# A change to a kernel

A Trainium2 kernel in raw Bass. Each change is traced through the code before it is run; then its result is given, and at the end why.

## The inputs

From the reference program:

~~~python
kernel_name = 'mk_gnn_preln_d4_gnn_r16_48b6d7'
~~~

The reference program's inputs, by name, type and shape:

~~~text
x: float32 [6250, 128]
src: int32 [106250]
dst: int32 [106250]
edge_weight: float32 [106250]
L0_gnn_reaction_features: float32 [3125, 128]
L0_gnn_W: float32 [2, 128, 128]
L0_gnn_att: float32 [2, 256]
L0_gnn_bias: float32 [2, 128]
L0_gnn_gamma: float32 [2, 128]
L0_gnn_beta: float32 [2, 128]
L1_gnn_mW1: float32 [256, 128]
L1_gnn_mb1: float32 [128]
L1_gnn_mW2: float32 [128, 128]
L1_gnn_mb2: float32 [128]
L1_gnn_uW1: float32 [256, 128]
L1_gnn_ub1: float32 [128]
L1_gnn_uW2: float32 [128, 128]
L1_gnn_ub2: float32 [128]
L2_gnn_W_src: float32 [128, 128]
L2_gnn_b_src: float32 [128]
L2_gnn_W_dst: float32 [128, 128]
L2_gnn_b_dst: float32 [128]
L2_gnn_W1a: float32 [128, 128]
L2_gnn_W1b: float32 [128, 128]
L2_gnn_b1: float32 [128]
L2_gnn_W2: float32 [128, 128]
L2_gnn_b2: float32 [128]
L2_gnn_W3: float32 [128, 128]
L2_gnn_b3: float32 [128]
L2_gnn_ln_g: float32 [128]
L2_gnn_ln_b: float32 [128]
L2_gnn_Wg1a: float32 [128, 128]
L2_gnn_Wg1b: float32 [128, 128]
L2_gnn_bg1: float32 [128]
L2_gnn_Wg2: float32 [128, 1]
L2_gnn_bg2: float32 [1]
L2_gnn_W_out: float32 [128, 128]
L2_gnn_b_out: float32 [128]
L3_gnn_W1: float32 [128, 128]
L3_gnn_a_src1: float32 [4, 32]
L3_gnn_a_dst1: float32 [4, 32]
L3_gnn_b1: float32 [128]
L3_gnn_W2: float32 [128, 128]
L3_gnn_a_src2: float32 [4, 32]
L3_gnn_a_dst2: float32 [4, 32]
L3_gnn_b2: float32 [128]
~~~

## The kernel

This version passes the check below. Parts that the changes do not touch are left out, as marked.

~~~python
from collections import namedtuple
from contextlib import ExitStack
import numpy as np
import concourse.bass as bass
from concourse import mybir
F32 = mybir.dt.float32
I32 = mybir.dt.int32
BF16 = mybir.dt.bfloat16
ALU = mybir.AluOpType
ACT = mybir.ActivationFunctionType
AX = mybir.AxisListType
N = 6250
K = 106250
D = 128
RF = 3125
NB = 49
# ... lines 17 to 28 left out
U = 8
BIG = 1e30
TINY = 1e-37
EPS = 1e-5
# ... lines 33 to 35 left out
NO = NG // 2
# ... lines 37 to 65 left out
def turn(j, u, lag, n=NG, unroll=U):
# ... lines 67 to 69 left out
def sweep(late, body, n=NG, unroll=U):
# ... lines 71 to 75 left out
def build(nc, a, out):
    ctx = ExitStack()
    dram = lambda n, s, d=F32: nc.dram_tensor(n, s, d, kind="Internal").ap()
    sb = lambda n, s, d=F32: ctx.enter_context(nc.sbuf_tensor(n, s, d))
    sem = lambda n: ctx.enter_context(nc.semaphore(n))
    with ctx:
# ... lines 82 to 86 left out
        X = sb("X", [128, NB, D])
        H = sb("H", [128, NB, D])
        ACC = sb("ACC", [128, NB, 133])
# ... lines 90 to 95 left out
        WT = sb("WT", [128, 1400])
        WK = sb("WK", [128, 8704])
# ... lines 98 to 100 left out
        accf = ACC[:, :, :].rearrange("p b d -> p (b d)")
# ... lines 102 to 115 left out
        s_own = {"ve": sem("own_ve"), "po": sem("own_po"), "ac": sem("own_ac")}
        own_at = {"ve": 0, "po": 0, "ac": 0}
        def own(eng, name, ins):
            own_at[name] += 1
            ins.then_inc(s_own[name], 1)
            eng.wait_ge(s_own[name], own_at[name])
# ... lines 122 to 125 left out
        def rep(v, n):
            return v.unsqueeze(1).broadcast_to([128, n, v.shape[1]])
# ... lines 128 to 141 left out
        S = Signals(*(sem("p_" + n) for n in NAMES))
        s_ring = [sem(f"ring{r}") for r in range(8)]
        OB = [t[:, 784 * i:784 * i + 784].bitcast(BF16) for t, n in
              ((flat(X[:, :, :]), 8), (flat(ACC[:, :, :]), 8), (flat(H[:, :, :]), 8), (WK[:, 0:1568], 2)) for i in range(n)]
# ... lines 146 to 148 left out
        OHL = [WK[:, 1568 + 2048 * i:3616 + 2048 * i].rearrange("p (t n) -> p t n", n=128) for i in range(2)]
# ... lines 150 to 235 left out
                own(ve, "ve", ve.tensor_scalar(ti, key, 7, None, ALU.arith_shift_right))
                own(ve, "ve", ve.tensor_copy(blkb[o], ti))
                own(ve, "ve", ve.tensor_scalar(ti, key, 127, None, ALU.bitwise_and))
                own(ve, "ve", ve.tensor_copy(tf, ti))
                own(ve, "ve", ve.tensor_copy(words[:, 2 * o, :], oth))
                own(ve, "ve", ve.scalar_tensor_tensor(tf, words[:, 2 * o, :], 128.0, tf, ALU.mult, ALU.add))
                own(ve, "ve", ve.tensor_scalar(words[:, 2 * o, :], tf, 1.0, None, ALU.add))
# ... lines 243 to 258 left out
        def tables_ve(ve, o):
# ... lines 260 to 262 left out
            ve.tensor_reduce(n, bt(tot), AX.X, ALU.add).then_inc(s_n, 1)
            tots, sums = V[0:CH, 0:CW], V[0:CH, CW:2 * CW]
            own(ve, "ve", ve.tensor_copy(tots.rearrange("p (b t) -> p b t", t=TC), bt(tot)))
            own(ve, "ve", ve.tensor_tensor_scan(sums, mask[0:CH, :], tots, 0.0, ALU.mult, ALU.add))
            ve.tensor_tensor(bt(tsum), sums.rearrange("p (b t) -> p b t", t=TC), bt(tot), ALU.subtract)
            ve.wait_ge(s_below, o + 1)
            own(ve, "ve", ve.tensor_scalar(cti, cnt, 255.0, None, ALU.add))
            own(ve, "ve", ve.tensor_scalar(pdi, cti, 8, 8, ALU.arith_shift_right, ALU.arith_shift_left))
            own(ve, "ve", ve.tensor_copy(pad, pdi))
            own(ve, "ve", ve.tensor_tensor_scan(cum, one49[0:CH, :], pad, 0.0, ALU.mult, ALU.add))
            own(ve, "ve", ve.tensor_tensor(base, cum, pad, ALU.subtract))
            own(ve, "ve", ve.tensor_tensor(pli, base, pre, ALU.add))
            ve.tensor_scalar(rwi, pli, 5, None, ALU.arith_shift_right)
            own(ve, "ve", ve.tensor_scalar(fri, pli, SLOTS - 1, None, ALU.bitwise_and))
            own(ve, "ve", ve.tensor_tensor(last_, n, fri, ALU.add))
            ve.tensor_scalar(nz, n, 0.0, None, ALU.is_gt)
            own(ve, "ve", ve.tensor_scalar(lsi, last_, float(SLOTS - 1), None, ALU.add))
            own(ve, "ve", ve.tensor_scalar(tci, lsi, 5, None, ALU.arith_shift_right))
            own(ve, "ve", ve.tensor_tensor(tch, nz, tci, ALU.mult))
            own(ve, "ve", ve.tensor_tensor_scan(cut, one49[0:CH, :], tch, 0.0, ALU.mult, ALU.add))
            ve.tensor_copy(first[:, NB:NB + 1], cut[:, NB - 1:NB])
            own(ve, "ve", ve.tensor_tensor(first[:, 0:NB], cut, tch, ALU.subtract))
            own(ve, "ve", ve.scalar_tensor_tensor(pkb, first[:, 0:NB], float(SLOTS), fri, ALU.mult, ALU.add))
            ve.tensor_tensor(bt(pk), bt(tsum), pkb.unsqueeze(2).broadcast_to([CH, NB, TC]), ALU.add).then_inc(s_pk, 1)
            own(ve, "ve", ve.tensor_tensor(place[:, 0:NB], rwi, first[:, 0:NB], ALU.subtract))
            ve.tensor_copy(step[:, 0:1], place[:, 0:1])
            own(ve, "ve", ve.tensor_tensor(step[:, 1:NB + 1], place[:, 1:NB + 1], place[:, 0:NB], ALU.subtract))
            if o == 1:
                ve.wait_ge(s_pm, NP)
            for h in range(2):
                mb = WK[0:CH, 1568:1568 + 64 * (NB + 1)].rearrange("p (j b) -> p j b", b=NB + 1)
                own(ve, "ve", ve.tensor_tensor(mb, first.unsqueeze(1).broadcast_to([CH, 64, NB + 1]),
                                               iof[0:CH, 64 * h:64 * h + 64].unsqueeze(2).broadcast_to([CH, 64, NB + 1]), ALU.is_le))
                own(ve, "ve", ve.tensor_tensor(mb, mb, step.unsqueeze(1).broadcast_to([CH, 64, NB + 1]), ALU.mult))
                own(ve, "ve", ve.tensor_reduce(rowf[:, 64 * h:64 * h + 64], mb, AX.X, ALU.add))
# ... lines 298 to 329 left out
        def place_ve(ve, o, k):
# ... lines 331 to 336 left out
            ve.tensor_reduce(qf[:, r, :].rearrange("p (c t) -> p c t", c=2), V.rearrange("p (c t b) -> p c t b", c=2, t=TC),
                             AX.X, ALU.add).then_inc(s_q, 1)
            if o == 0:
                mark_ve(ve, 1, k)
            elif k == of_x:
                ve.memset(X[:, NB - 1, :], 0.0).then_inc(s_x0, 1)
            ve.wait_ge(s_q, x + 1)
            own(ve, "ve", ve.tensor_copy(qi[:, r, :], qf[:, r, :]))
            ve.tensor_scalar(ii[:, r, :], qi[:, r, :], SLOTS - 1, None, ALU.bitwise_and)
            own(ve, "ve", ve.tensor_scalar(ji[:, r, :], qi[:, r, :], 5, None, ALU.arith_shift_right))
# ... lines 347 to 349 left out
            own(ve, "ve", ve.tensor_tensor(OHH, iof[:, 0:SLOTS].unsqueeze(1).broadcast_to([128, 16, SLOTS]),
                                           ii[:, r, :].unsqueeze(2).broadcast_to([128, 16, SLOTS]), ALU.is_equal))
# ... lines 352 to 358 left out
        def place_ac(ac):
            for x in range(2 * NP + 1):
                if x < 2 * NP:
# ... lines 362 to 365 left out
                    for t in range(ONACT):
                        last = ac.activation(OHL[r][:, t, :], iof[:, :], ACT.Abs, bias=nj[:, r, t:t + 1])
                    own(ac, "ac", last)
                    ac.activation(OHL[r][:, 0:ONACT, :], OHL[r][:, 0:ONACT, :], ACT.Relu, bias=onec, scale=-1.0).then_inc(s_oha, 1)
# ... lines 370 to 382 left out
                po.wait_ge(s_ev, x + 1)
                for q in range(2):
                    if 2 * k + q >= 1:
                        po.wait_ge(s_sc[o], 16 * (2 * k + q))
                    po.indirect_dma_start(
                        out=recd[o], out_offset=bass.IndirectOffsetOnAxis(ap=ROWI[:, o, 2 * k + q:2 * k + q + 1], axis=0),
                        in_=OUT[x % 4][:, 64 * q:64 * q + 64], in_offset=None, compute_op=ALU.add).then_inc(s_sc[o], 16)
        def credit_po(po):
            for s in (*S, s_kp, s_kt, s_kb, s_kn, s_kh):
                po.drain().then_inc(s, CREDIT)
        def ordered_sp(sp, o):
            sp.wait_ge(s_sc[0], 32 * NP)
            sp.wait_ge(s_sc[1], 32 * NP)
            sp.dma_start(LD[o].rearrange("p (c f) -> p c f", c=8),
                         recd[o][0:PIECES, :].rearrange("(c p k) f -> p c (k f)", p=116, k=4)).then_inc(s_rec[o], 16)
        def blocks_pe(pe, o):
            pe.matmul(PS[0:NB, 0, 480 + o:481 + o], nch[o], ONF[0:CH, 0:1], start=True, stop=True).then_inc(s_cb, 1)
            pe.wait_ge(s_cq, o + 1)
            pe.matmul(PS[0:NB, 0, 490 + o:491 + o], UF[0:NB, 0:NB], cbq[0:NB, o:o + 1], start=True, stop=True).then_inc(s_bq, 1)
            pe.wait_ge(s_bc, o + 1)
            pe.wait_ge(s_ev, 2 * NP)
            pe.matmul(PS[0:1, 4 + o, 0:NT // 2], ONF[0:NB, 0:1], from_, start=True, stop=True).then_inc(s_bl, 1)
        def blocks_ve(ve, o):
            ve.wait_ge(s_cb, o + 1)
            own(ve, "ve", ve.tensor_scalar(cbi[0:NB, o:o + 1], PS[0:NB, 0, 480 + o:481 + o], 255.0, None, ALU.add))
            own(ve, "ve", ve.tensor_scalar(cbi[0:NB, o:o + 1], cbi[0:NB, o:o + 1], 8, None, ALU.arith_shift_right))
            ve.tensor_copy(cbq[0:NB, o:o + 1], cbi[0:NB, o:o + 1]).then_inc(s_cq, 1)
            ve.wait_ge(s_bq, o + 1)
            own(ve, "ve", ve.tensor_copy(bsq[0:NB, o:o + 1], PS[0:NB, 0, 490 + o:491 + o]))
            ve.tensor_scalar(from_, io464[0:NB, :], bsq[0:NB, o:o + 1], None, ALU.is_ge).then_inc(s_bc, 1)
            ve.wait_ge(s_bl, o + 1)
            ve.tensor_scalar(BLK[0:1, o, :], PS[0:1, 4 + o, 0:NT // 2], -1.0, None, ALU.add).then_inc(s_blr, 1)
        def ordered_pe(pe, o):
            if o == 1:
                pe.wait_ge(s_blr, 2)
            pe.wait_ge(s_rec[o], 16)
            for w in range(2):
                for c in range(8):
                    piece = LD[o].rearrange("p (c s w) -> p c s w", c=8, w=2)[:, c, :, w]
                    mm = pe.matmul(PS[:, 4 * o + 2 * w + c // 4, 116 * (c % 4):116 * (c % 4) + 116], piece, ident[0:116, 0:116],
                                   start=True, stop=True)
            mm.then_inc(s_back, 1)
        def ordered_ve(ve, o):
            ve.wait_ge(s_back, o + 1)
            half = lambda v: v.rearrange("p (h t) -> p h t", h=2)
            named, weight = (PS[:, 4 * o + 2 * w:4 * o + 2 * w + 2, 0:NT // 2] for w in (o, 1 - o))
            own(ve, "ve", ve.tensor_scalar(half(gi), named, -1.0, None, ALU.add))
            ve.tensor_copy(half(WGT[:, o, :]), weight)
            ve.tensor_scalar(gl, gi, 127, None, ALU.bitwise_and).then_inc(s_sorted, 1)
            ve.wait_ge(s_sorted, o + 1)
            ve.tensor_tensor(LOW[:, o, :], gl, gi, ALU.min)
            own(ve, "ve", ve.tensor_scalar(go, gi, 7, None, ALU.arith_shift_right))
            own(ve, "ve", ve.scalar_tensor_tensor(gi, go, 0.0, spread, ALU.is_lt, ALU.mult))
            own(ve, "ve", ve.tensor_tensor(IDX[:, o, :], go, gi, ALU.add))
            if o == 1:
                own(ve, "ve", ve.tensor_scalar(IDX[:, 2, :], IDX[:, 1, :], RF - 1, None, ALU.min))
        def load_x_sp(sp):
            sp.wait_ge(s_x0, 1)
            for b in range(0, NB - 1, 4):
                sp.dma_start(X[:, b:b + 4, :], rows_of(a["x"], b, 4, 128)).then_inc(s_x, 16)
            sp.dma_start(X[0:N - (NB - 1) * 128, NB - 1, :], a["x"][(NB - 1) * 128:N, :]).then_inc(s_x, 16)
        BNN = WK[:, 8000:8294].rearrange("p (b s) -> p b s", s=6)
        MVN = WK[:, 8300:8398].rearrange("p (b s) -> p b s", s=2)
        RSN, PWN, NMN = WK[:, 8400:8449], WK[:, 8450:8499], WK[:, 8500:8549]
# ... lines 447 to 472 stand in the diff
                BLK[0:1, o, bass.ds(g * n, n)], engines=[eng.engine], min_val=0, max_val=NB - 1,
                skip_runtime_bounds_check_because="node numbers are below 6250, so blocks are below 49")
            return v
        def four(g):
            return slice(g * 4, g * 4 + 4) if isinstance(g, int) else bass.ds(g * 4, 4)
        def low(o, g):
            return LOW[:, o, four(g)].unsqueeze(2).broadcast_to([128, 4, 128])
        def landed(g, r, n, base):
            return base + 64 * (g // n + 1) if isinstance(g, int) else (g - r % n) * (64 // n) + (base + 64)
        def rows_po(po, p, idx, table, G, g):
            n = RING[ORDER[p]]
            for k in range(4):
                t = 4 * g + k
                po.indirect_dma_start(
                    out=G[:, g % n, k, :], out_offset=None, in_=table,
                    in_offset=bass.IndirectOffsetOnAxis(ap=IDX[:, idx, t:t + 1], axis=0)).then_inc(s_ring[g % n], 16)
        TB = [B2[:, 3300 + 768 * i:4068 + 768 * i] for i in range(4)]
        TBt, TBo = [t[:, 0:256].bitcast(BF16) for t in TB], [t[:, 256:768] for t in TB]
        TBu = [t[:, 256:768].bitcast(BF16).rearrange("p (n two) -> p n two", two=2)[:, :, 1] for t in TB]
        TBb = [B2[0:15, 6400 + 256 * i:6656 + 256 * i].bitcast(BF16) for i in range(4)]
        s_kh, s_kp, s_kt = sem("k_onehot"), sem("k_turned"), sem("k_read")
        s_kb, s_kn = sem("k_bits"), sem("k_bits_read")
        s_kd = [sem(f"k_kept{i}") for i in range(4)]
        s_k0 = [sem(f"k_kept0{i}") for i in range(4)]
        kat = lambda o: CREDIT + NG * (1 - o)
        def kept(eng, o, g, r):
            if g >= 4:
                if o:
                    eng.wait_ge(s_kd[r % 4], kept_before(1) + 48 * (g // 4))
                else:
                    eng.wait_ge(s_k0[r % 4], 32 * (g // 4))
        def streamed(eng, p, g, r):
            base, n = kept_before(p), KEPT[ORDER[p]]
            eng.wait_ge(s_kd[r % 4], base + n * (g // 4 + 1) if isinstance(g, int) else (g - r % 4) * (n // 4) + (base + n))
        def stream_sp(sp, p, o, ST):
            at, ring = raised_before(p)
            for g in range(NG):
                sp.wait_ge(S.ag, at.ag + g - 3)
                sp.dma_start(ST[:, g % 4, :], oht[o][g]).then_inc(s_kd[g % 4], 16)
        def split_ve(ve, part, whole, tmp):
            own(ve, "ve", ve.tensor_copy(part(0), whole))
            own(ve, "ve", ve.tensor_tensor(tmp, whole, part(0), ALU.subtract))
            own(ve, "ve", ve.tensor_copy(part(1), tmp))
            own(ve, "ve", ve.tensor_tensor(part(2), tmp, part(1), ALU.subtract))
        def bits_ve(ve):
            own(ve, "ve", ve.tensor_copy(pidi, pidx))
            for k in range(7):
                last = ve.tensor_scalar(bti[:, k:k + 1], pidi, k, 1, ALU.arith_shift_right, ALU.bitwise_and)
            own(ve, "ve", last)
            ve.tensor_copy(BITS[:, 0:7], bti)
            ve.tensor_copy(BITS[:, 7:14], bti)
            ve.memset(BITS[:, 14:15], 1.0)
            own(ve, "ve", ve.tensor_scalar(bbi, pidx, 7.0, None, ALU.is_ge))
            own(ve, "ve", ve.tensor_scalar(bsc, bbi, -2.0, 1.0, ALU.mult, ALU.add))
        def bits_pe(pe, o, g, r, OT, bank, n):
            pe.wait_ge(s_kt, kat(o) + g + 1)
            pe.wait_ge(s_kn, kat(o) + g + 1 - n)
            pe.matmul(PS[0:15, bank + r % n, :], BITS[:, 0:15], OT[r % 4], start=True, stop=True).then_inc(s_kb, 1)
        def bits_ac(ac, o, g, r, TO, bank, n):
            ac.wait_ge(s_kb, kat(o) + g + 1)
            ac.activation(TO[r % 4], PS[0:15, bank + r % n, :], ACT.Identity, bias=bbi[0:15, :],
                          scale=bsc[0:15, :]).then_inc(s_kn, 1)
        def k_ve(ve, g, r):
            kept(ve, 0, g, r)
# ... lines 537 to 577 left out
        def a_ve(ve, p, l):
            at, ring = raised_before(p)
            def body(j, u):
                m, e, x, f, w = turn(j, u, 3), turn(j, u, 5), turn(j, u, 8), turn(j, u, 0), turn(j, u, 6)
                if m:
# ... lines 583 to 587 left out
                    ve.tensor_reduce(aTM, PS[:, qm:qm + 1, :].rearrange("p b (q n) -> p (b q) n", n=256),
                                     AX.X, ALU.max).then_inc(S.tm, 1)
# ... lines 590 to 639 left out
                if e:
                    ve.wait_ge(S.e2, at.e2 + ge + 1)
                    ve.tensor_tensor(aE, aLR, as2[:, :, 1], ALU.subtract).then_inc(S.e3, 1)
# ... lines 643 to 652 left out
                if m:
# ... lines 654 to 661 left out
                    ve.tensor_tensor(aDD[:, rm, 4:6], aY[:, qm, :, 0], aY[:, qm, :, 2], ALU.subtract).then_inc(S.m5, 1)
            ve.memset(aNB, -BIG)
            own(ve, "ve", ve.tensor_scalar(aVA, LOW[:, 0, :], 0.0, None, ALU.is_ge))
            meet(ve)
            sweep(8, body)
        def a_ac(ac, p):
            at, ring = raised_before(p)
            def body(j, u):
                if f := turn(j, u, 1):
# ... lines 671 to 673 left out
                    ac.activation(aN1, aOH[:, r, :, :].rearrange("p k n -> p (k n)"), ACT.Identity, bias=aNB,
                                  scale=BIG).then_inc(S.n1, 1)
# ... lines 676 to 678 left out
                    for k in range(4):
                        i = ac.activation(aXR[:, r % 4, k, :], aN1[:, 128 * k:128 * k + 128], ACT.Identity,
                                          bias=aG[:, r, k, 128:129])
# ... lines 682 to 770 left out
        def b_ve(ve, p):
            at, ring = raised_before(p)
            def body(j, u):
# ... lines 774 to 786 left out
                if f := turn(j, u, 3):
# ... lines 788 to 798 left out
                    ve.tensor_tensor(bE[:, q, :], bLR[:, q, :], bG[:, r % 4, :, 129], ALU.subtract).then_inc(S.e3, 1)
# ... lines 800 to 851 left out
        def f_ve(ve, p):
            at, ring = raised_before(p)
            def body(j, u):
# ... lines 855 to 869 left out
                if f := turn(j, u, 2):
# ... lines 871 to 881 left out
                    ve.tensor_tensor(bE[:, q, :], bLR[:, q, :], bG[:, r % 4, :, 129], ALU.subtract).then_inc(S.e3, 1)
# ... lines 883 to 950 left out
        def c_ac(ac, p):
            at, ring = raised_before(p)
            def body(j, u):
                if f := turn(j, u, 2):
# ... lines 955 to 957 left out
                    ac.activation(cR[:, r % 2, :, 0:128], cZ[:, r % 2, :].rearrange("p (k d) -> p k d", d=128),
                                  ACT.Relu).then_inc(S.r, 1)
# ... lines 960 to 986 left out
        hf, xf = flat(H[:, :, :]), flat(X[:, :, :])
# ... lines 988 to 998 left out
        def d_po(po, p):
            at, ring = raised_before(p)
            meet(po)
            for j in range(NG + 6):
                g = j - 6
                if g % 2 == 1 and g > 0:
# ... lines 1005 to 1007 left out
                    po.tensor_tensor(dRS[:, h:h + 2, :], dVE[:, h:h + 2, :], dPW, ALU.pow).then_inc(S.rs, 2)
# ... lines 1009 to 1011 left out
        def d_ve(ve, p):
            at, ring = raised_before(p)
            def body(j, u):
# ... lines 1015 to 1055 left out
                if l:
                    ve.wait_ge(S.gp, at.gp + gl + 1)
                    ve.wait_ge(S.th, at.th + gl - 1)
                    ve.tensor_reduce(dGL[:, rl % 2, :], dGP, AX.X, ALU.add).then_inc(S.gl, 1)
# ... lines 1060 to 1066 left out
                if z:
                    ve.wait_ge(S.mm, at.mm + gz + 1)
                    ve.tensor_scalar(dVE[:, vz, :], dMV[:, vz, :, 1], EPS, None, ALU.add).then_inc(S.mv, 1)
# ... lines 1070 to 1074 left out
        def d_ac(ac, p):
            at, ring = raised_before(p)
            def body(j, u):
                if f := turn(j, u, 6):
# ... lines 1079 to 1081 left out
                    ac.activation(dTH[:, r % 2, :], dGL[:, r % 2, :], ACT.Tanh, bias=bg2, scale=0.5).then_inc(S.th, 1)
                if f := turn(j, u, 5):
# ... lines 1084 to 1086 left out
                    ac.activation(dH2, PS[:, 5, :], ACT.Gelu, bias=b2c).then_inc(S.h2, 1)
# ... lines 1088 to 1100 left out
                if f := turn(j, u, 8):
# ... lines 1102 to 1105 left out
                    for k in range(4):
                        i = ac.activation(dR[:, q, k, 0:128], dZ3[:, g % 3, 128 * k:128 * k + 128], ACT.Identity,
                                          bias=dNM[:, q, k:k + 1], scale=dGW[:, q, k:k + 1])
# ... lines 1109 to 1210 left out
        def e_ve(ve, p, o):
            at, ring = raised_before(p)
            def peak(g, s):
                b, i = 2 * (s % 2), s // 2
                ve.wait_ge(S.xt, at.xt + 4 * g + s + 1)
                ve.tensor_reduce(eM2[:, g, b:b + 2, 2 * i:2 * i + 2, 1] if isinstance(g, int)
                                 else eM2[:, bass.ds(g, 1), b:b + 2, 2 * i:2 * i + 2, 1].rearrange("p o h i -> p (o h) i"),
                                 PS[:, b:b + 2, :].rearrange("p b (q n) -> p b q n", n=256), AX.X,
# ... lines 1219 to 1227 left out
            def body(j, u):
# ... lines 1229 to 1241 left out
                if e:
# ... lines 1243 to 1245 left out
                    ve.tensor_reduce(eS2.rearrange("p k c h -> p (k c) h"),
                                     es2.rearrange("p k c s h -> p (k c) h s"), AX.X, ALU.add).then_inc(S.e1, 1)
# ... lines 1248 to 1256 left out
                if e:
                    ve.wait_ge(S.e3, at.e3 + ge + 1)
                    ve.tensor_tensor(eE, eLR, eS2[:, :, 1, :], ALU.subtract).then_inc(S.p3, 1)
# ... lines 1260 to 1265 left out
                if m:
# ... lines 1267 to 1285 left out
                    ve.tensor_tensor(eDD[:, rm, 32:48].rearrange("p (i h) -> p i h", h=4), eLi[:, :, :, 0],
                                     eLi[:, :, :, 1], ALU.subtract).then_inc(S.m5, 1)
                    ve.wait_ge(S.m4, at.m4 + gm + 1)
                    ve.tensor_tensor(eD1, eLi[:, :, :, 1], eY3[:, qm, :, 0, :], ALU.subtract).then_inc(S.m6, 1)
# ... lines 1290 to 1292 left out
                    ve.tensor_tensor(eY3[:, qm, :, 2, :], eD1, eY3[:, qm, :, 1, :], ALU.subtract).then_inc(S.ns, 1)
# ... lines 1294 to 1302 left out
        def e_ac(ac, p, o, d):
            at, ring = raised_before(p)
            def body(j, u):
# ... lines 1306 to 1310 left out
                if f := turn(j, u, 2, NO, UO):
# ... lines 1312 to 1318 left out
                    for k in range(6):
                        for h in range(4):
                            i = ac.activation(eR[:, q, k, 33 * h:33 * h + 33], eG[:, r, k, 33 * h:33 * h + 33], ACT.Copy,
                                              scale=eEX[:, r, 4 * k + h:4 * k + h + 1])
# ... lines 1323 to 1375 left out
        def turn4(pe, bank, T, n):
            for k in range(n):
                t = pe.transpose(PS[:, bank, 128 * k:128 * k + 128], T(k), ident[:, :])
# ... lines 1379 to 1383 left out
        def times(pe, outs, n, terms):
            for k in range(n):
                for i, (HT, w) in enumerate(terms):
# ... lines 1387 to 1391 left out
        bia, gam, bet = (WT[:, 140 + 128 * i:268 + 128 * i] for i in range(3))
        W0t = wk512(2)[:, 0:128]
        RFt = ACC[:, 0:25, 0:128]
        ITEMS0 = [(H, b0, n, 129) for b0, n in GROUPS] + [(ACC, b, min(4, 25 - b), 1) for b in range(0, 25, 4)]
# ... lines 1396 to 1404 left out
        def l0_sp(sp, l):
# ... lines 1406 to 1408 left out
            sp.dma_start(bia, bcast(a["L0_gnn_bias"][l], 128)).then_inc(s_w0, 16)
            sp.dma_start(gam, bcast(a["L0_gnn_gamma"][l], 128)).then_inc(s_w0, 16)
            sp.dma_start(bet, bcast(a["L0_gnn_beta"][l], 128)).then_inc(s_w0, 16)
# ... lines 1412 to 1422 left out
        def l0_pe(pe, l):
# ... lines 1424 to 1428 left out
            for t in range(N0 + 1):
                if t < N0:
                    T, b0, n, w = ITEMS0[t]
                    if T is ACC:
# ... lines 1433 to 1435 left out
                    turn4(pe, t % 2, lambda k: T[:, b0 + k, 0:128], n).then_inc(s_tr, 1)
                if t >= 1:
                    i = t - 1
                    T, b0, n, w = ITEMS0[i]
# ... lines 1440 to 1448 left out
            ac.activation(W0t, PS[:, 7, 0:128], ACT.Copy).then_inc(s_wtc, 1)
            z = N0 * l
            for t in range(N0):
                n = ITEMS0[t][2]
                ac.wait_ge(s_tr, z + t + 1)
                if t >= 2:
                    ac.wait_ge(s_pr, z + t - 1)
                ac.activation(wk512(t % 2)[:, 0:128 * n], PS[:, t % 2, 0:128 * n], ACT.Copy).then_inc(s_ht, 1)
        def l0_ve(ve, l):
            ve.memset(ACC[:, 24, 0:128], 0.0).then_inc(s_rfc, 1)
            own(ve, "ve", ve.memset(NV[:, :, 0:6] if l else NV[:, :, :], 0.0))
            for i in range(4):
                last = ve.memset(flat(TS0[i]), 0.0)
            own(ve, "ve", last)
            ve.wait_ge(s_wp, l + 1)
            ve.tensor_copy(Wc0[:, 128:130], PS[:, 7, 0:2]).then_inc(s_wc, 1)
            z = N0 * l
            for t in range(N0):
                T, b0, n, w = ITEMS0[t]
                ve.wait_ge(s_pr, z + t + 1)
                P = wide(2 + 2 * (t % 2), n, w)
                if w == 1:
                    ve.tensor_copy(NV[:, b0:b0 + n, 4], P[:, :, 0]).then_inc(s_ts, 1)
                    continue
                if t >= 4:
                    stored(ve, l, t - 4)
                ve.tensor_copy(TS0[t % 4][:, 0:n, 0:129], P)
                ve.tensor_copy(NV[:, b0:b0 + n, 0], P[:, :, 128]).then_inc(s_ts, 1)
            ve.wait_ge(s_ts, z + N0)
            SF = aSF.rearrange("p (b c) -> p b c", c=2)
            ve.tensor_copy(SF[:, :, 0], NV[:, :, 4])
            ve.memset(SF[:, :, 1], -BIG)
            own(ve, "ve", ve.memset(flat(ACC[:, :, :]), 0.0))
        s_eo, s_eod = sem("eout"), sem("eout_stored")
        def l0_mid_ve(ve, l):
            SF = aSF.rearrange("p (b c) -> p b c", c=2)
            own(ve, "ve", ve.tensor_scalar(S1, ACC[:, :, 128], TINY, None, ALU.max))
            own(ve, "ve", ve.reciprocal(S1, S1))
            own(ve, "ve", ve.tensor_tensor(S3, SF[:, :, 0], SF[:, :, 1], ALU.add))
            own(ve, "ve", ve.scalar_tensor_tensor(NV[:, :, 5], S3, 0.2, S3, ALU.mult, ALU.max))
            own(ve, "ve", ve.tensor_scalar(S2, NV[:, :, 6], TINY, None, ALU.max))
            own(ve, "ve", ve.reciprocal(S2, S2))
            own(ve, "ve", ve.tensor_scalar(S3, NV[:, :, 6], 0.0, None, ALU.is_gt))
            own(ve, "ve", ve.tensor_tensor(S2, S2, S3, ALU.mult))
            own(ve, "ve", ve.tensor_tensor(S2, S2, S1, ALU.mult))
            own(ve, "ve", ve.tensor_tensor(S2, S2, S1, ALU.mult))
            own(ve, "ve", ve.tensor_tensor(ACC[:, 0:25, 0:128], ACC[:, 0:25, 0:128],
                                           S2[:, 0:25].unsqueeze(2).broadcast_to([128, 25, 128]), ALU.mult))
            ve.tensor_copy(ACC[:, :, 128:130], NV[:, :, 4:6]).then_inc(s_eo, 1)
            if l == 0:
                ve.tensor_copy(B2[:, 0:NB], NV[:, :, 0])
            else:
                split_ve(ve, lambda i: BP[:, 0:3 * NB].rearrange("p (b i) -> p b i", i=3)[:, :, i], NV[:, :, 0], S3)
            ve.wait_ge(s_eod, 16 * (l + 1))
            ve.memset(flat(ACC[:, :, :]), 0.0)
        def l0_mid_sp(sp, l):
            sp.wait_ge(s_eo, l + 1)
            sp.dma_start(rows_of(tab[TW], 0, 25, TW), ACC[:, 0:25, 0:TW]).then_inc(s_eod, 16)
            sp.wait_ge(s_eod, 16 * (l + 1))
        s_pre, s_act = sem("pre_tanh"), sem("tanh")
        A = ACC[:, :, 0:128]
        per = lambda v: v.unsqueeze(2).broadcast_to([128, NB, 128])
        def l0_end_ve(ve, l):
            own(ve, "ve", ve.tensor_scalar(S2, ACC[:, :, 128], TINY, None, ALU.max))
# ... lines 1513 to 1536 stand in the diff
                stats_po(po, 4)
        w1, w2, u1, u2 = WT[:, 0:256], WT[:, 256:384], WT[:, 384:640], WT[:, 640:768]
        mb1, mb2, ub1, ub2 = (WT[:, 768 + 128 * i:896 + 128 * i] for i in range(4))
        two = lambda v: v.rearrange("(c p) d -> p c d", p=128)
        c2 = lambda v: v.rearrange("p (c d) -> p c d", c=2)
        SQ3 = SQP.rearrange("p (b i c) -> p b i c", i=3, c=128)
        SQT, SQU = (B2[:, 9420 + 512 * i:9932 + 512 * i].rearrange("p (b c) -> p b c", c=128) for i in range(2))
        TS1 = [wk512(4 + i).rearrange("p (b c) -> p b c", c=128) for i in range(4)]
        s_w1 = sem("w1")
        s_tr1, s_ht1, s_pr1, s_ta1, s_sq1 = (sem("l1_" + n) for n in ("tr", "ht", "pr", "ta", "sq"))
        def l1_sp(sp):
            sp.dma_start(c2(w1), two(a["L1_gnn_mW1"])).then_inc(s_w1, 16)
            sp.dma_start(w2, a["L1_gnn_mW2"]).then_inc(s_w1, 16)
            sp.dma_start(c2(u1), two(a["L1_gnn_uW1"])).then_inc(s_w1, 16)
            sp.dma_start(u2, a["L1_gnn_uW2"]).then_inc(s_w1, 16)
            for d_, n in ((mb1, "mb1"), (mb2, "mb2"), (ub1, "ub1"), (ub2, "ub2")):
                sp.dma_start(d_, bcast(a["L1_gnn_" + n], 128)).then_inc(s_w1, 16)
            for i, (b0, n) in enumerate(GROUPS):
                sp.wait_ge(s_ta1, i + 1)
                sp.dma_start(rows_of(tab[128], b0, n, 128), TS1[i % 4][:, 0:n, :]).then_inc(s_st[(NGR * 2 + i) % 4], 16)
            for i in range(NGR - 4, NGR):
                stored(sp, 2, i)
        def l1_pe(pe):
            for t in range(NGR + 1):
                if f := staged(t, 0):
                    i, b0, n = f
                    if i >= 2:
                        pe.wait_ge(s_ht1, i - 1)
                    turn4(pe, i % 2, lambda k: H[:, b0 + k, :], n).then_inc(s_tr1, 1)
                if f := staged(t, 1):
                    i, b0, n = f
                    pe.wait_ge(s_w1, 128)
                    pe.wait_ge(s_ht1, i + 1)
                    if i >= 2:
                        pe.wait_ge(s_ta1, i - 1)
                        pe.wait_ge(s_sq1, i - 1)
                    times(pe, wide(2 + 2 * (i % 2), n, 256), n, [(wk512(i % 2), w1)]).then_inc(s_pr1, 1)
        def l1_ac(ac):
            for t in range(NGR + 1):
                if f := staged(t, 0):
                    i, b0, n = f
                    ac.wait_ge(s_tr1, i + 1)
                    if i >= 2:
                        ac.wait_ge(s_pr1, i - 1)
                    ac.activation(wk512(i % 2)[:, 0:128 * n], PS[:, i % 2, 0:128 * n], ACT.Copy).then_inc(s_ht1, 1)
                if f := staged(t, 1):
                    i, b0, n = f
                    ac.wait_ge(s_pr1, i + 1)
                    if i >= 4:
                        stored(ac, 2, i - 4)
                    ac.activation(TS1[i % 4][:, 0:n, :], wide(2 + 2 * (i % 2), n, 256)[:, :, 0:128],
                                  ACT.Copy).then_inc(s_ta1, 1)
        def l1_ve(ve):
            ve.memset(flat(ACC[:, :, :]), 0.0)
            ve.wait_ge(s_w1, 128)
            for i, (b0, n) in enumerate(GROUPS):
                ve.wait_ge(s_ta1, i + 1)
                ve.tensor_tensor(SQT[:, 0:n, :], wide(2 + 2 * (i % 2), n, 256)[:, :, 128:256], rep(mb1, n),
                                 ALU.add).then_inc(s_sq1, 1)
                ve.wait_ge(s_sq1, i + 1)
                split_ve(ve, lambda k: SQ3[:, b0:b0 + n, k, :], SQT[:, 0:n, :], SQU[:, 0:n, :])
        (s_ua, s_uah, s_up, s_um, s_ub, s_ubh, s_uc, s_uch, s_uq, s_uz, s_ur, s_ud, s_udh, s_uo, s_uy, s_uf) = (
            sem("u_" + n) for n in ("a", "ah", "p", "m", "b", "bh", "c", "ch", "q", "z", "r", "d", "dh", "o", "y", "f"))
        u512 = [[wk512(2 * i), wk512(2 * i + 1)] for i in range(7)]
        uAH, uM, uBH, uCH, uZ, uDH, uF = u512
        def u_pe(pe):
            for t in range(NGR + 6):
                if f := staged(t, 0):
# ... lines 1605 to 1607 left out
                    turn4(pe, 0, lambda k: ACC[:, b0 + k, 0:128], n).then_inc(s_ua, 1)
# ... lines 1609 to 1614 left out
                if f := staged(t, 2):
# ... lines 1616 to 1618 left out
                    turn4(pe, 3, lambda k: H[:, b0 + k, :], n).then_inc(s_uc, 1)
# ... lines 1620 to 1642 left out
        def u_ac(ac):
            for t in range(NGR + 6):
# ... lines 1645 to 1658 left out
                if f := staged(t, 3):
                    i, b0, n = f
                    ac.wait_ge(s_uz, i + 1)
                    ac.activation(uZ[i % 2][:, 0:128 * n], uZ[i % 2][:, 0:128 * n], ACT.Relu).then_inc(s_ur, 1)
# ... lines 1663 to 1668 left out
                if f := staged(t, 5):
                    i, b0, n = f
                    ac.wait_ge(s_uy, i + 1)
                    ac.activation(uF[i % 2][:, 0:128 * n], uF[i % 2][:, 0:128 * n], ACT.Relu).then_inc(s_uf, 1)
        def u_ve(ve):
            for t in range(NGR + 6):
                if f := staged(t, 1):
# ... lines 1676 to 1679 left out
                    own(ve, "ve", ve.tensor_tensor(M, ACC[:, b0:b0 + n, 128:129].broadcast_to([128, n, 128]),
                                                   rep(mb2, n), ALU.mult))
                    ve.wait_ge(s_up, i + 1)
                    ve.tensor_tensor(M, M, slim(1, n), ALU.add).then_inc(s_um, 1)
                if f := staged(t, 3):
# ... lines 1685 to 1688 left out
                    ve.tensor_tensor(by128(uZ[i % 2])[:, 0:n, :], slim(4, n), rep(ub1, n), ALU.add).then_inc(s_uz, 1)
                if f := staged(t, 5):
                    i, b0, n = f
                    F = by128(uF[i % 2])[:, 0:n, :]
                    ve.wait_ge(s_uo, i + 1)
                    ve.tensor_tensor(F, slim(6, n), rep(ub2, n), ALU.add).then_inc(s_uy, 1)
                    ve.wait_ge(s_uf, i + 1)
                    last = ve.tensor_tensor(X[:, b0:b0 + n, :], X[:, b0:b0 + n, :], F, ALU.add)
            own(ve, "ve", last)
# ... lines 1698 to 1710 left out
        def l2_sp(sp):
# ... lines 1712 to 1719 left out
            sp.dma_start(xs, flat(X[:, :, :])).then_inc(s_xs, 16)
            for i, (b0, n) in enumerate(GROUPS):
# ... lines 1722 to 1728 left out
        def l2_pe(pe):
# ... lines 1730 to 1738 left out
            for t in range(NGR + 1):
                if f := staged(t, 0):
# ... lines 1741 to 1743 left out
                    turn4(pe, i % 2, lambda k: H[:, b0 + k, :], n).then_inc(s_tr2, 1)
# ... lines 1745 to 1754 left out
        def l2_ac(ac):
# ... lines 1756 to 1758 left out
            for i, (b0, n) in enumerate(GROUPS):
# ... lines 1760 to 1763 left out
        def l2_ve(ve):
            ve.memset(flat(ACC[:, :, :]), 0.0)
# ... lines 1766 to 1769 left out
            for i in range(2):
# ... lines 1771 to 1773 left out
                last = ve.tensor_copy(bsr[i], PS[:, 3 + i, 0:256])
            own(ve, "ve", last)
            ve.tensor_tensor(bsr[1], bsr[1], b1g, ALU.add).then_inc(s_fc, 1)
            ve.wait_ge(s_fc, 1)
            for i, (b0, n) in enumerate(GROUPS):
# ... lines 1779 to 1781 left out
                ve.tensor_tensor(TS2[i % 4][:, 0:n, :], wide(2, n, 256), rep(bsr[0], n), ALU.add).then_inc(s_ta2, 1)
                ve.wait_ge(s_pb2, i + 1)
                ve.tensor_tensor(SB[:, b0:b0 + n, :], wide(4, n, 256), rep(bsr[1], n), ALU.add).then_inc(s_tb2, 1)
        s_vs, s_vt, s_vh, s_vp, s_vy = s_ua, s_uah, s_up, s_um, s_ub
        vS, vU, vH, vY = ([wk512(2 * i), wk512(2 * i + 1)] for i in range(4))
        def v_sp(sp):
            sp.dma_start(flat(X[:, :, :]), xs).then_inc(s_xl, 16)
        def v_ve(ve):
            for t in range(NGR + 2):
                if f := staged(t, 0):
                    i, b0, n = f
                    T, Q = by128(vS[i % 2])[:, 0:n, :], by128(vU[i % 2])[:, 0:n, :]
                    if i >= 2:
                        ve.wait_ge(s_vt, NGR + i - 1)
                    ve.tensor_tensor(T, ACC[:, b0:b0 + n, 0:128], rep(gb, n), ALU.mult)
                    own(ve, "ve", ve.tensor_tensor(Q, ACC[:, b0:b0 + n, 128:129].broadcast_to([128, n, 128]),
                                                   rep(bb, n), ALU.mult))
                    ve.tensor_tensor(T, T, Q, ALU.add).then_inc(s_vs, 1)
                if f := staged(t, 2):
                    i, b0, n = f
                    Y = by128(vY[i % 2])[:, 0:n, :]
                    ve.wait_ge(s_vp, NGR + i + 1)
                    ve.tensor_tensor(Y, slim(2 + i % 2, n), rep(bob, n), ALU.add).then_inc(s_vy, 1)
                    ve.wait_ge(s_xl, 16)
                    ve.wait_ge(s_vy, NGR + i + 1)
                    last = ve.tensor_tensor(X[:, b0:b0 + n, :], X[:, b0:b0 + n, :], Y, ALU.add)
            own(ve, "ve", last)
# ... lines 1809 to 1822 left out
        def v_ac(ac):
            for i, (b0, n) in enumerate(GROUPS):
# ... lines 1825 to 1838 left out
        AH = ACC[:, :, 0:132].rearrange("p b (h c) -> p b h c", c=33)
# ... lines 1840 to 1842 left out
        def l3_sp(sp, d):
# ... lines 1844 to 1848 left out
            for j, n in enumerate(("a_src", "a_dst")):
# ... lines 1850 to 1852 left out
            if d == 0:
                sp.dma_start(xs, flat(H[:, :, :])).then_inc(s_xs, 16)
# ... lines 1855 to 1858 left out
        def l3_pe(pe, d):
# ... lines 1860 to 1872 left out
            for t in range(NGR + 1):
                if f := staged(t, 0):
# ... lines 1875 to 1877 left out
                    turn4(pe, i % 2, lambda k: H[:, b0 + k, :], n).then_inc(s_tr3, 1)
# ... lines 1879 to 1894 left out
        def l3_ac(ac, d):
# ... lines 1896 to 1898 left out
            for i, (b0, n) in enumerate(GROUPS):
# ... lines 1900 to 1906 left out
            for h in range(4):
                last = ac.activation(eEP[:, h, :], PS[:, h, 0:464], ACT.Copy)
            own(ac, "ac", last)
        def l3_ve(ve, d):
# ... lines 1911 to 1916 left out
            if d == 0:
                for h in range(4):
                    last = ve.tensor_scalar(eSL[:, h, 0:12].rearrange("p (s c) -> p s c", c=4),
# ... lines 1920 to 1922 left out
                    last = ve.memset(eSL[:, h, 26:27], -BIG)
                last.then_inc(s_qs, 1)
                ve.wait_ge(s_qs, s_qs_at + 2)
                own(ve, "ve", ve.tensor_copy(eSEL, PS[0:27, 6, 0:256].bitcast(BF16).rearrange("p (h n) -> p h n", h=4)))
# ... lines 1927 to 1930 left out
            own(ve, "ve", ve.tensor_copy(eBB, PS[:, 7, 0:464]))
            own(ve, "ve", ve.tensor_tensor(eEQ[:, 1:464], eBB[:, 1:464], eBB[:, 0:463], ALU.is_equal))
            own(ve, "ve", ve.tensor_scalar(eEQ, eEQ, -1.0, BIG, ALU.add, ALU.mult))
# ... lines 1934 to 1938 left out
            for i, (b0, n) in enumerate(GROUPS):
                ve.wait_ge(s_pr3, z + i + 1)
                P = wide(2 + 2 * (i % 2), n, 136)
                ve.tensor_copy(HN[:, b0:b0 + n, 0:132].rearrange("p b (h c) -> p b h c", c=33)[:, :, :, 0:32],
                               P[:, :, 0:128].rearrange("p b (h c) -> p b h c", c=32))
                ve.tensor_copy(HN[:, b0:b0 + n, 132:136], P[:, :, 128:132])
                ve.tensor_copy(SF3[:, b0:b0 + n, 4:8], P[:, :, 128:132])
                ve.tensor_copy(SF3[:, b0:b0 + n, 0:4], P[:, :, 132:136]).then_inc(s_ts3, 1)
# ... lines 1947 to 1951 left out
            own(ve, "ve", ve.tensor_copy(esp(0), es))
            own(ve, "ve", ve.tensor_tensor(Q2, es, esp(0), ALU.subtract))
            own(ve, "ve", ve.tensor_copy(esp(1), Q2))
            ve.tensor_tensor(esp(2), Q2, esp(1), ALU.subtract).then_inc(s_es3, 1)
            ve.wait_ge(s_es3, d + 1)
            own(ve, "ve", ve.tensor_copy(edp(0), ed))
            own(ve, "ve", ve.tensor_tensor(Q2, ed, edp(0), ALU.subtract))
            own(ve, "ve", ve.tensor_copy(edp(1), Q2))
            ve.tensor_tensor(edp(2), Q2, edp(1), ALU.subtract)
            ve.tensor_copy(ACC[:, :, 0:132], HN[:, :, 0:132])
            ve.wait_ge(s_qm, 2 + d + 1)
            for h in range(4):
                last = ve.tensor_copy(eM2[:, 0:NO, h, :, 0], PS[:, 4 + h, 0:464].rearrange("p (g i) -> p g i", i=4))
            own(ve, "ve", last)
        s_out, s_fin = sem("out_ready"), sem("out_stored")
        def l3_end_ve(ve, d):
            own(ve, "ve", ve.reciprocal(Q1, AH[:, :, :, 32]))
            own(ve, "ve", ve.tensor_scalar(Q1, Q1, 0.5, None, ALU.mult))
            for h in range(4):
                last = ve.tensor_tensor(AH[:, :, h, 0:32], AH[:, :, h, 0:32],
                                        Q1[:, :, h:h + 1].broadcast_to([128, NB, 32]), ALU.mult)
            own(ve, "ve", last)
            for h in range(4):
                last = ve.tensor_tensor(X[:, :, 32 * h:32 * h + 32], X[:, :, 32 * h:32 * h + 32], AH[:, :, h, 0:32], ALU.add)
            own(ve, "ve", last)
            ve.tensor_tensor(X[:, :, :], X[:, :, :], rep(bo, NB), ALU.add).then_inc(s_out, 1)
        def l3_back_sp(sp):
            sp.dma_start(flat(H[:, :, :]), xs).then_inc(s_hl, 16)
            sp.wait_ge(s_hl, 16)
        def store_sp(sp):
            sp.wait_ge(s_out, 2)
            sp.dma_start(out[0:(NB - 1) * 128, :].rearrange("(b p) d -> p b d", p=128), X[:, 0:NB - 1, :]).then_inc(s_fin, 16)
            sp.dma_start(out[(NB - 1) * 128:N, :], X[0:N - (NB - 1) * 128, NB - 1, :]).then_inc(s_fin, 16)
            sp.wait_ge(s_fin, 32)
        block = ctx.enter_context(nc.Block())
        @block.gpsimd
        def _(po):
            setup_po(po)
            meet(po)
            scatter_po(po)
            stats_po(po, 1)
            for l in range(2):
                meet(po)
                if l == 0:
                    credit_po(po)
                a_po(po, 2 * l)
                meet(po)
                meet(po)
                f_po(po, 3) if l else b_po(po, 1)
                meet(po)
                l0_end_po(po, l)
                meet(po)
            meet(po)
            c_po(po, 4)
            meet(po)
            stats_po(po, 5)
            meet(po)
            d_po(po, 5)
            meet(po)
            stats_po(po, 6)
            meet(po)
            for d in range(2):
                e_po(po, 6 + d, d)
                meet(po)
                meet(po)
        @block.vector
        def _(ve):
            setup_ve(ve)
            meet(ve)
            words_ve(ve)
            for k in range(NP):
                mark_ve(ve, 0, k)
            for o in range(2):
                tables_ve(ve, o)
# ... lines 2026 to 2032 stand in the diff
                ordered_ve(ve, o)
            for l in range(2):
                l0_ve(ve, l)
                if l == 0:
                    bits_ve(ve)
                meet(ve)
                a_ve(ve, 2 * l, l)
                meet(ve)
                l0_mid_ve(ve, l)
                meet(ve)
                f_ve(ve, 3) if l else b_ve(ve, 1)
                meet(ve)
                l0_end_ve(ve, l)
                meet(ve)
            l1_ve(ve)
            meet(ve)
# ... lines 2049 to 2061 stand in the diff
                e_ve(ve, 6 + d, d)
                meet(ve)
                l3_end_ve(ve, d)
                meet(ve)
        @block.scalar
        def _(ac):
            meet(ac)
            place_ac(ac)
            norm_ac(ac, 1)
            for l in range(2):
                l0_ac(ac, l)
                meet(ac)
                a_ac(ac, 2 * l)
                meet(ac)
                meet(ac)
                f_ac(ac, 3) if l else b_ac(ac, 1)
                meet(ac)
                l0_end_ac(ac, l)
                meet(ac)
            l1_ac(ac)
            meet(ac)
# ... lines 2083 to 2095 stand in the diff
                e_ac(ac, 6 + d, d, d)
                meet(ac)
                meet(ac)
        @block.tensor
        def _(pe):
            meet(pe)
            for k in range(NP):
                count_pe(pe, 0, k)
            for o in range(2):
                tables_pe(pe, o)
                place_pe(pe, o)
            for o in range(2):
                blocks_pe(pe, o)
            for o in range(2):
                ordered_pe(pe, o)
            pe.wait_ge(s_sorted, 2)
            pe.wait_ge(s_normed, 1)
            for l in range(2):
                l0_pe(pe, l)
                meet(pe)
                a_pe(pe, 2 * l)
                meet(pe)
                meet(pe)
                f_pe(pe, 3) if l else b_pe(pe, 1)
                meet(pe)
                meet(pe)
            l1_pe(pe)
            meet(pe)
            c_pe(pe, 4)
            meet(pe)
            u_pe(pe)
            meet(pe)
            l2_pe(pe)
            d_pe(pe, 5)
            meet(pe)
            v_pe(pe)
            meet(pe)
            for d in range(2):
                l3_pe(pe, d)
                e_pe(pe, 6 + d, d, d)
                meet(pe)
                meet(pe)
        @block.sync
        def _(sp):
            setup_sp(sp)
            meet(sp)
            load_x_sp(sp)
            for o in range(2):
                ordered_sp(sp, o)
            for l in range(2):
                l0_sp(sp, l)
                meet(sp)
                meet(sp)
                meet(sp)
                l0_mid_sp(sp, l)
                meet(sp)
                if l == 0:
                    k1_sp(sp)
                else:
                    f_sp(sp, 3)
                meet(sp)
                meet(sp)
            l1_sp(sp)
            meet(sp)
# ... lines 2160 to 2191 left out
~~~

## The check

Each version is built for the chip and then run in the instruction-level simulator with its race detector on. The run must end, and the outputs must be finite and agree with the reference within bounds. A version can fail by a data race, a semaphore race, a deadlock, NaN or inf, wrong values, a read of memory that it has not written, or a refusal by the build. The simulator fills memory that was never written with NaN and refuses most reads of bytes that still belong to an earlier tile. The race detector takes semaphore waits and drains, with what follows from them, as order. Queue order serves between TensorE's matmuls and transposes, except in the row-tile case below; on another engine it does not order a compute instruction's write after an earlier compute instruction's read, whatever the distance. It also counts as data races, when nothing orders them, two engines on one PSUM bank and 32-partition quadrant, reads included; two matmuls from different row tiles of one tiling mode into one bank and quadrant; and two Pool instructions in which different Q7 cores both read or both write the same 16 partitions, the cores being counted from each operand's start partition. A wait on an engine's compute instruction covers its earlier compute instructions. Most reads of SBUF or PSUM bytes last written under another tensor's name are refused, padding included.

## Change 1, to the kernel above

~~~diff
--- before.py
+++ after.py
@@ -447,26 +447,44 @@
         S1, S2, S3 = WK[:, 8550:8599], WK[:, 8600:8649], WK[:, 8650:8699]
         s_var, s_rstd, s_scale, s_normed = sem("var"), sem("rstd"), sem("scale"), sem("normed")
         norms = {"ve": 0, "po": 0, "ac": 0}
-        def stats_ve(ve, T, n):
-            for b in range(NB):
+        PARTS = ((0, 13), (13, 25), (25, 37), (37, 49))
+        def part_no(n, i):
+            return 4 * (n - 1) + i + 1
+        def stats_ve(ve, T, n, i):
+            lo, hi = PARTS[i]
+            for b in range(lo, hi):
                 last = ve.bn_stats(BNN[:, b, :], T[:, b, 0:128])
             own(ve, "ve", last)
-            for b in range(NB):
+            for b in range(lo, hi):
                 last = ve.bn_aggr(MVN[:, b, :], BNN[:, b, :])
             own(ve, "ve", last)
-            ve.memset(PWN, -0.5)
-            ve.tensor_scalar(RSN, MVN[:, :, 1], EPS, None, ALU.add).then_inc(s_var, 1)
-            ve.wait_ge(s_rstd, n)
+            if i == 0:
+                ve.memset(PWN, -0.5)
+            ve.tensor_scalar(RSN[:, lo:hi], MVN[:, lo:hi, 1], EPS, None, ALU.add).then_inc(s_var, 1)
+        def scale_ve(ve, n, i):
+            lo, hi = PARTS[i]
+            ve.wait_ge(s_rstd, part_no(n, i))
+            ve.scalar_tensor_tensor(NMN[:, lo:hi], MVN[:, lo:hi, 0], -1.0, RSN[:, lo:hi], ALU.mult,
+                                    ALU.mult).then_inc(s_scale, 1)
         def stats_po(po, n):
-            po.wait_ge(s_var, n)
-            po.tensor_tensor(RSN, RSN, PWN, ALU.pow).then_inc(s_rstd, 1)
-        def norm_ve(ve, n, k):
-            stats_ve(ve, X, n)
-            ve.scalar_tensor_tensor(NMN, MVN[:, :, 0], -1.0, RSN, ALU.mult, ALU.mult).then_inc(s_scale, 1)
-        def norm_ac(ac, k):
-            ac.wait_ge(s_scale, k)
-            for b in range(NB):
-                last = ac.activation(H[:, b, :], X[:, b, :], ACT.Relu, bias=NMN[:, b:b + 1], scale=RSN[:, b:b + 1])
+            for i, (lo, hi) in enumerate(PARTS):
+                po.wait_ge(s_var, part_no(n, i))
+                po.tensor_tensor(RSN[:, lo:hi], RSN[:, lo:hi], PWN[:, lo:hi], ALU.pow).then_inc(s_rstd, 1)
+        def norm_ve(ve, n):
+            for i in range(4):
+                stats_ve(ve, X, n, i)
+                if i:
+                    scale_ve(ve, n, i - 1)
+            scale_ve(ve, n, 3)
+        def scaled_ac(ac, T, U, f, n, i):
+            lo, hi = PARTS[i]
+            ac.wait_ge(s_scale, part_no(n, i))
+            for b in range(lo, hi):
+                last = ac.activation(T[:, b, 0:128], U[:, b, 0:128], f, bias=NMN[:, b:b + 1], scale=RSN[:, b:b + 1])
+            return last
+        def norm_ac(ac, n):
+            for i in range(4):
+                last = scaled_ac(ac, H, X, ACT.Relu, n, i)
             last.then_inc(s_normed, 1)
         def blocks(eng, o, g, n=2):
             _, v = nc.values_load_multi_w_load_instructions(
@@ -1513,24 +1531,46 @@
             own(ve, "ve", ve.reciprocal(S2, S2))
             own(ve, "ve", ve.tensor_scalar(S3, ACC[:, :, 128], 0.0, None, ALU.is_gt))
             own(ve, "ve", ve.tensor_tensor(S2, S2, S3, ALU.mult))
-            own(ve, "ve", ve.tensor_tensor(A, A, per(S2), ALU.mult))
-            own(ve, "ve", ve.tensor_tensor(A, A, rep(bia, NB), ALU.add))
-            stats_ve(ve, ACC, 2 + l)
-            own(ve, "ve", ve.tensor_tensor(A, A, per(MVN[:, :, 0]), ALU.subtract))
-            own(ve, "ve", ve.tensor_tensor(A, A, per(RSN), ALU.mult))
-            own(ve, "ve", ve.tensor_tensor(A, A, rep(gam, NB), ALU.mult))
-            own(ve, "ve", ve.tensor_tensor(A, A, rep(bet, NB), ALU.add))
-            ve.tensor_tensor(A, A, H[:, :, :], ALU.add).then_inc(s_pre, 1)
+            def summed(i):
+                lo, hi = PARTS[i]
+                for b in range(lo, hi):
+                    last = ve.scalar_tensor_tensor(A[:, b, :], A[:, b, :], S2[:, b:b + 1], bia, ALU.mult, ALU.add)
+                own(ve, "ve", last)
+                stats_ve(ve, ACC, 2 + l, i)
+            def added(i):
+                lo, hi = PARTS[i]
+                P = A[:, lo:hi, :]
+                ve.wait_ge(s_normed, 1 + 4 * l + i + 1)
+                own(ve, "ve", ve.tensor_tensor(P, P, rep(gam, hi - lo), ALU.mult))
+                own(ve, "ve", ve.tensor_tensor(P, P, rep(bet, hi - lo), ALU.add))
+                ve.tensor_tensor(P, P, H[:, lo:hi, :], ALU.add).then_inc(s_pre, 1)
+            def joined(i):
+                lo, hi = PARTS[i]
+                ve.wait_ge(s_act, 4 * l + i + 1)
+                own(ve, "ve", ve.tensor_tensor(X[:, lo:hi, :], X[:, lo:hi, :], H[:, lo:hi, :], ALU.add))
+                stats_ve(ve, X, 4, i)
+            for t in range(4 + (4 if l else 2)):
+                if t < 4:
+                    summed(t)
+                if 0 <= t - 1 < 4:
+                    scale_ve(ve, 2 + l, t - 1)
+                if 0 <= t - 2 < 4:
+                    added(t - 2)
+                if l and 0 <= t - 3 < 4:
+                    joined(t - 3)
+                if l and 0 <= t - 4 < 4:
+                    scale_ve(ve, 4, t - 4)
+        def l0_end_ac(ac, l):
+            for t in range(6):
+                if t < 4:
+                    scaled_ac(ac, A, A, ACT.Identity, 2 + l, t).then_inc(s_normed, 1)
+                if t >= 2:
+                    lo, hi = PARTS[t - 2]
+                    ac.wait_ge(s_pre, 4 * l + t - 1)
+                    ac.activation(H[:, lo:hi, :], A[:, lo:hi, :], ACT.Tanh).then_inc(s_act, 1)
             if l == 1:
-                ve.wait_ge(s_act, 2)
-                own(ve, "ve", ve.tensor_tensor(X[:, :, :], X[:, :, :], H[:, :, :], ALU.add))
-                norm_ve(ve, 4, 2)
-        def l0_end_ac(ac, l):
-            ac.wait_ge(s_pre, l + 1)
-            ac.activation(H[:, :, :], A, ACT.Tanh).then_inc(s_act, 1)
-            if l == 1:
-                ac.wait_ge(s_act, 2)
-                norm_ac(ac, 2)
+                ac.wait_ge(s_act, 8)
+                norm_ac(ac, 4)
         def l0_end_po(po, l):
             stats_po(po, 2 + l)
             if l == 1:
@@ -2026,7 +2066,7 @@
                 for k in range(NP):
                     place_ve(ve, o, k)
             ve.wait_ge(s_x, 16 * 13)
-            norm_ve(ve, 1, 1)
+            norm_ve(ve, 1)
             for o in range(2):
                 blocks_ve(ve, o)
             for o in range(2):
@@ -2049,13 +2089,13 @@
             c_ve(ve, 4)
             meet(ve)
             u_ve(ve)
-            norm_ve(ve, 5, 3)
+            norm_ve(ve, 5)
             meet(ve)
             l2_ve(ve)
             d_ve(ve, 5)
             meet(ve)
             v_ve(ve)
-            norm_ve(ve, 6, 4)
+            norm_ve(ve, 6)
             meet(ve)
             for d in range(2):
                 l3_ve(ve, d)
@@ -2083,13 +2123,13 @@
             c_ac(ac, 4)
             meet(ac)
             u_ac(ac)
-            norm_ac(ac, 3)
+            norm_ac(ac, 5)
             meet(ac)
             l2_ac(ac)
             d_ac(ac, 5)
             meet(ac)
             v_ac(ac)
-            norm_ac(ac, 4)
+            norm_ac(ac, 6)
             meet(ac)
             for d in range(2):
                 l3_ac(ac, d)
~~~

### Trace

1. Hunks in order.
 - Hunk 1: `stats_ve`, `stats_po`, `norm_ve` and `norm_ac` are cut into four block ranges `PARTS`. `scale_ve` and `scaled_ac` are new. Buffers are BNN, MVN, RSN, PWN, NMN, X, H and ACC. Semaphores s_var, s_rstd and s_scale now count four per normalisation through `part_no`. s_normed gets one per `norm_ac`.
 - Hunk 2: `l0_end_ve` becomes a software pipeline of `summed`, `scale_ve`, `added`, `joined`, and for l=1 the scale of n=4. `l0_end_ac` applies the normalisation in place on A, then Tanh into H. s_pre and s_act count four per layer and s_normed four more per layer.
 - Hunks 3 to 5: calls become `norm_ve(ve, 1)`, `5`, `6` and `norm_ac(ac, 5)`, `6`.

2. Counts of the first normalisation. `part_no(1, i)` gives 1, 2, 3, 4. VectorE issues stats 0, stats 1, scale 0, stats 2, scale 1, stats 3, scale 2, scale 3. Each stats ends in one s_var increment, each scale waits s_rstd at its own number. Pool waits s_var 1 to 4 in order and raises s_rstd to 4. ScalarE waits s_scale 1 to 4, then raises s_normed to 1, matching `pe.wait_ge(s_normed, 1)`. No wait asks for something issued later, so this stage ends.

3. Does Pool see PWN written for every part at n=1? `if i == 0: ve.memset(PWN, -0.5)` covers columns 8450 to 8498, and the following `tensor_scalar` on VectorE carries s_var. A wait on that instruction covers the memset. The ranges 0:13, 13:25, 25:37 and 37:49 cover all 49 columns. All Pool operands start at partition 0, so each Q7 core stays on its own partitions. The first write is sound.

4. Numbers over all normalisations. n=2 uses 5 to 8 (layer 0), n=3 uses 9 to 12 and n=4 uses 13 to 16 (layer 1), then 17 to 20 and 21 to 24. In layer 1 the two are interleaved on VectorE: `summed(3)` at t=3 raises s_var to 12, and `joined(0)` later in the same t raises it to 13. At t=4 `scale_ve(3, 3)` raises s_scale to 12 before `scale_ve(4, 0)` raises it to 13. Pool runs `stats_po(po, 3)` and then `stats_po(po, 4)`. Monotone order holds, with one incrementing engine for each semaphore.

5. Deadlock in layer 1? ScalarE: t=0 scaled 0, t=1 scaled 1, t=2 scaled 2 then tanh 0, t=3 scaled 3 then tanh 1, t=4 tanh 2, t=5 tanh 3. VectorE at t=3 issues scale 2, `added(1)` (s_normed 7, from scaled 1), then `joined(0)` (s_act 5, tanh 0). Tanh 0 sits behind scaled 2, whose scale was issued just above, and needs s_pre 5 from `added(0)` at t=2. At t=6 `joined(3)` needs s_act 8, tanh 3, which needs s_pre 8 from `added(3)` at t=5. The last trip t=7 runs only `scale_ve(4, 3)`. No cycle. For l=0, t runs 0 to 5 and `added(3)` comes at 5.

6. s_normed targets: `1 + 4 * l + i + 1` is 2 to 5 for l=0 and 6 to 9 for l=1. ScalarE raises it 1, then to 5, then to 9, then `norm_ac(ac, 4)` to 10 after the loop. These agree.

7. A in place: can ScalarE overwrite A blocks 0:13 while bn_stats still reads them? `own(ve, "ve", last)` after bn_stats waits for it, and s_var, s_rstd and s_scale follow. `added(0)` writes A only after s_normed. Tanh reads A after s_pre. This chain closes.

8. H: `added` reads H and its increment s_pre precedes Tanh's write. `joined(i)` reads H after s_act, and its `own` precedes scale 13+i, on which `norm_ac(ac, 4)` waits before writing H for that part. ScalarE's read-back of its own work waits `s_act, 8`. Closed.

9. MVN, RSN and NMN reuse between n=3 and n=4. `joined(0)` writes BNN, MVN[0:13] and RSN[0:13]. Earlier readers: `scale_ve(3, 0)` on VectorE, and scaled 0 on ScalarE. The VectorE queue alone does not order the write after that read. `added(0)` waits s_normed 6, raised after ScalarE waited s_scale 9, which `scale_ve(3, 0)` raised. That orders the read before. The Pool pow on part 0 is before s_rstd 9, waited by `scale_ve(3, 0)`. For part 3, `joined(3)` at t=6 follows s_rstd 12, waited at t=4. Sliced buffers are fine.

10. PWN is not sliced: the memset writes the whole of it whenever i is 0. Is every Pool read of PWN for n=3 finished when `stats_ve(ve, X, 4, 0)` runs? That call is in `joined(0)` at t=3. Its predecessors on VectorE:
 - t=3 `summed(3)` ends with s_var reaching 12, which releases Pool's `po.tensor_tensor(RSN[:, 37:49], RSN[:, 37:49], PWN[:, 37:49], ALU.pow)`.
 - t=3 `scale_ve(3, 2)` waits s_rstd at `part_no(3, 2)` = 11. This covers Pool parts 0 to 2, not 3.
 - t=3 `added(1)` waits s_normed 7: scaled 1, dependent on s_rstd 10.
 - t=3 `joined(0)` waits s_act 5: tanh 0, behind scaled 2, dependent on s_scale 11 and so s_rstd 11.
 - The `own` waits count VectorE alone.
 The first VectorE wait for s_rstd 12 is `scale_ve(3, 3)` at t=4, after the memset.

11. Could Pool's own side give the order? Pool waits s_var 12 before the read, which lies before the memset on VectorE. Nothing makes the memset wait for Pool's read of columns 37:49, that is WK columns 8487:8499. The memset writes all 49 columns of the same partitions. The Trainium skill says engines are independent and synchronise only through semaphores, and that unsynchronised access to the same memory is a hazard. The value -0.5 is unchanged, so numbers would survive, yet the pair is an unordered write and read. The removed form had `ve.wait_ge(s_rstd, n)` inside `stats_ve`, ahead of any next memset.

12. Do other memsets of PWN meet this? n=2: scale 3 of n=1 waited s_rstd 4. n=3: the layer-0 pipeline waited s_rstd 8. n=5 and n=6 likewise follow the last scale of the previous normalisation. Only n=4 overlaps n=3.

13. Operands of the new instructions: `scalar_tensor_tensor` with S2[:, b:b+1] as a per-partition scalar and `bia` [128,128], and `ac.activation` with [128,1] scale and bias from SBUF, are legal forms. The sum A*S2 + bia and the Identity normalisation x*rstd - mean*rstd equal the old algebra. No earlier failure appears in these.

14. Weighing: counts, progress and values hold. The one fault is the PWN memset of n=4 against Pool's part 3 of n=3. No happens-before path exists on any schedule, so a detector working from waits should report it. The forecast is a data race in the end of layer 1.

Verdict before the run: it fails with a data race (chance of passing: 5 in 100).

### Result

The version failed with a data race.

~~~text
RaceCondition: Single-core race (core 0)
WRITE(WK) without proper synchronization with prior op READ(WK) which is Pool instruction #3950, but this WRITE is only synchronized with Pool instructions through #3949.
Prior Instruction I-13167 :  PL TensorTensor wait:S[var]>=12 out=[dt.float32@WK_set+8437:[[8704, 128], [1, 12]]] in=[dt.float32@WK_set+8437:[[8704, 128], [1, 12]], dt.float32@WK_set+8487:[[8704, 128], [1, 12]]] op=AluOpType.pow  update:S[rstd]++1
Current Instruction I-93010 : DVE Memset wait:S[own_ve]>=484 out=[dt.float32@WK_set+8450:[[8704, 128], [1, 49]]] mode=Const constant=3204448256 
~~~

## Trying a fix

Steps 10 and 11 found it: the 49-column Memset at WK+8450 meets Pool instruction #3950, the S[var]>=12 pow reading WK+8487; VectorE is synchronised only through #3949. Each part must write only its own PWN slice, whose reader the same part's s_rstd wait covers.

~~~diff
--- before.py
+++ after.py
@@ -459,6 +459,5 @@
                 last = ve.bn_aggr(MVN[:, b, :], BNN[:, b, :])
             own(ve, "ve", last)
-            if i == 0:
-                ve.memset(PWN, -0.5)
+            ve.memset(PWN[:, lo:hi], -0.5)
             ve.tensor_scalar(RSN[:, lo:hi], MVN[:, lo:hi, 1], EPS, None, ALU.add).then_inc(s_var, 1)
         def scale_ve(ve, n, i):
~~~

In layer 1, `joined(i)` runs at t = i + 3, after `scale_ve(3, i)` waited for s_rstd 9 + i at t = i + 1, so the old read of each slice is ordered. The next `tensor_scalar` still carries s_var over the memset before Pool reads. No count or space changes. The risk is a fault hidden later, in the layer 1 tail or normalisations 5 and 6; the ordering around them looks closed. Chance of passing: 87 in 100.

The patched version passed the check.

The pass shows that the pair is gone and that no later fault was hidden behind it. The patched version was not run on a chip. It cures the fault and keeps the overlap, at the price of four sliced memsets per normalisation in place of one whole one. The cause's "must write only its own PWN slice" is too strong: `ve.wait_ge(s_rstd, 12)` before a whole memset in `joined(0)` would also order it.

## Why change 1 failed

The deciding rule comes from the check: only waits, drains and what follows from them order two engines. Before the change, `ve.wait_ge(s_rstd, n)` in `stats_ve` stood ahead of any later memset.

The Trainium skill's architecture page calls unsynchronised access to the same memory a hazard in general. Here the memset rewrote the same -0.5, so by the code's values only the checker likely objected; not run on a chip.

The trace in hindsight. Steps 10 and 11 decided it, and they hold. One phrase in step 8 is loose: after `ac.wait_ge(s_act, 8)`, `norm_ac(ac, 4)` reads X and overwrites the H that Tanh wrote, so the wait guards an overwrite and not a read-back.

The result settles whether another path orders Pool's part 3: none does. The patched version's pass is in line with step 12, which found only normalisation 4 overlapping, and with the progress and sliced-buffer arguments of steps 5 and 9 in the simulator. Its sliced memset follows the reasoning that step 9 applied to the other buffers.

To carry over. When a stage is split into parts and two of its rounds are overlapped, check each write that was not sliced, even of a constant, against the other engine's reads in every part of the previous round. Find which semaphore value the writer has waited for by then, itself or through a wait on another engine.
